# A change to a kernel

A Trainium2 kernel in raw Bass. Each change is traced through the code before it is run; then its result is given, and at the end why.

## The inputs

From the reference program:

~~~python
kernel_name = 'mk_vit_tower_d2_tok_img1024_r4_e45bf7'
~~~

The reference program's inputs, by name, type and shape:

~~~text
x: float32 [32, 3, 96, 96]
L0_tok_W_lin: float32 [256, 768]
L0_tok_b_lin: float32 [256]
L0_tok_class_token: float32 [1, 1, 256]
L0_tok_position_embeddings: float32 [1, 37, 256]
L0_attn_wq: float32 [16, 64, 256]
L0_attn_wk: float32 [16, 64, 256]
L0_attn_wv: float32 [16, 64, 256]
L0_attn_wo: float32 [256, 1024]
L0_ffn_w1: float32 [256, 1024]
L0_ffn_b1: float32 [1024]
L0_ffn_w2: float32 [1024, 256]
L0_ffn_b2: float32 [256]
L1_attn_Wq: float32 [256, 1024]
L1_attn_Wk: float32 [256, 1024]
L1_attn_Wv: float32 [256, 1024]
L1_attn_Wo: float32 [1024, 256]
L1_attn_bo: float32 [256]
L1_ffn_gate_weight: float32 [8, 256]
L1_ffn_w1: float32 [8, 1024, 256]
L1_ffn_b1: float32 [8, 1024]
L1_ffn_w2: float32 [8, 256, 1024]
L1_ffn_b2: float32 [8, 256]
~~~

## The kernel

This version passes the check below. Parts that the changes do not touch are left out, as marked.

~~~python
from contextlib import ExitStack
import concourse.bass as bass
from concourse import mybir
F32 = mybir.dt.float32
F32R = mybir.dt.float32r
BF16 = mybir.dt.bfloat16
I32 = mybir.dt.int32
ALU = mybir.AluOpType
ACT = mybir.ActivationFunctionType
AX_X = mybir.AxisListType.X
P = 128
B, C, IMG, PATCH = 32, 3, 96, 16
SIDE = IMG // PATCH
TOK = SIDE * SIDE + 1
D = 256
KD = D // P
KF = C * PATCH * PATCH // P
HEADS, DH = 16, 64
HD = HEADS * DH
KO = HD // P
FF = 1024
KH = FF // P
E = 8
TOPK = 4 * 256 * 6
NLOG = B * TOK * E
GI = 3
GW = GI * TOK + 1
NG = -(-B // GI)
NTOK = [min(GI, B - g * GI) * TOK for g in range(NG)]
T = (NG - 1) * GW + NTOK[-1]
GC = 3
CW = GC * GW
NC = -(-NG // GC)
CHUNKS = [(c * CW, min(CW, T - c * CW)) for c in range(NC)]
GROUPS = [list(range(c * GC, min((c + 1) * GC, NG))) for c in range(NC)]
QH = 4
NQ = HEADS // QH
QUADS = [(c, g, t) for c in range(NC) for g in GROUPS[c] for t in range(NQ)]
EPS = 1e-5
UNIT = 256.0
MAGIC = 1.5 * 2.0 ** 23
KNOT = 64.0
MAGIC_KNOT = MAGIC * KNOT
# ... lines 44 to 51 left out
S_B2M = S_B1M + E * KH
S_GATE = S_B2M + KD * E
S_END = S_GATE + KD * E
PIECE = KD * 1024
WSLOTS = 4
def vit_tower(nc, x, w_lin, weights, small, ident_in, mask_in, out):
    with ExitStack() as ctx:
        def sb(name, shape, dt=F32):
            return ctx.enter_context(nc.sbuf_tensor(name, shape, dt))
        def sem(name):
            return ctx.enter_context(nc.semaphore(name))
        h = sb("h", [P, KD, T])
        xn = sb("xn", [P, 2, KD, T], F32R)
        wslot = sb("wslot", [P, WSLOTS, 2, PIECE], F32R)
        raw = sb("raw", [P, 2, PIECE])
        hid = sb("hid", [P, 2, 2, KH * CW], F32R)
        work = sb("work", [P, HEADS, CW])
        vbuf = sb("vbuf", [P, 2, HD])
        probs = sb("probs", [P, 3, QH * GW])
        probsT = sb("probsT", [P, 2, QH * GW])
        xc = sb("xc", [P, 2, KD, CW])
        sq = sb("sq", [P, KD, CW])
        rs = sb("rs", [P, CW])
        rt = sb("rt", [P, CW])
        prm = sb("prm", [P, S_END])
# ... lines 77 to 79 left out
        gateR = sb("gateR", [P, 2, KD * E], F32R)
        ident = sb("ident", [P, P])
        identb = sb("identb", [P, P], BF16)
        maskf = sb("maskf", [P, 2, GW])
# ... lines 84 to 91 stand in the diff
        rsum = sb("rsum", [P, 4 * QH])
        logits = sb("logits", [P, NG * E])
        keys = sb("keys", [P, NG * E])
# ... lines 95 to 100 left out
        found = sb("found", [P, 1], I32)
        tryb = sb("tryb", [P, 1], I32)
        newb = sb("newb", [P, 1], I32)
        bank = {n: ctx.enter_context(nc.psum_tensor(n, [P, 512], F32))
                for n in ("D0", "D1", "S0", "S1", "T0", "T1", "O0", "O1")}
        BD = [bank["D0"], bank["D1"]]
        BS = [bank["S0"], bank["S1"]]
        BT = [bank["T0"], bank["T1"]]
        BO = [bank["O0"], bank["O1"]]
        BH = BD + BS
        small_in = sem("small_in")
        mats_in = sem("mats_in")
# ... lines 113 to 119 stand in the diff
        pool_line = sem("pool_line")
        consts = sem("consts")
        params = sem("params")
        masks = sem("masks")
        emb_mm = sem("emb_mm")
        h_set = sem("h_set")
        pads = sem("pads")
        ln_mean = [sem(f"ln_mean{n}") for n in range(4)]
        ln_xc = [sem(f"ln_xc{n}") for n in range(4)]
        ln_sq = [sem(f"ln_sq{n}") for n in range(4)]
        ln_var = [sem(f"ln_var{n}") for n in range(4)]
        ln_ln = [sem(f"ln_ln{n}") for n in range(4)]
        ln_rs = [sem(f"ln_rs{n}") for n in range(4)]
# ... lines 133 to 139 stand in the diff
        s_mm = [sem(f"s_mm{n}") for n in range(2)]
# ... lines 141 to 149 left out
        h_attn = [sem(f"h_attn{n}") for n in range(2)]
        ff1_mm = sem("ff1_mm")
        ff_t = sem("ff_t")
# ... lines 153 to 155 left out
        ff_knot = sem("ff_knot")
        ff_y0 = sem("ff_y0")
        ff_y1 = sem("ff_y1")
# ... lines 159 to 164 stand in the diff
        ff2_mm = sem("ff2_mm")
        ff2_ev = sem("ff2_ev")
        h_ff = sem("h_ff")
        log_mm = sem("log_mm")
# ... lines 169 to 172 left out
        gb_act = sem("gb_act")
# ... lines 174 to 177 left out
        m2_mm = sem("m2_mm")
        m_y = sem("m_y")
        h_moe = sem("h_moe")
        stored = sem("stored")
        FIRST_W = 1 + NC
        NSTART = FIRST_W + 2
        NPIECE = FIRST_W + len(weights)
        def piece_split(i):
            return (start_split, i + 1) if i < NSTART else (pool_split, i - NSTART + 1)
# ... lines 187 to 195 left out
        def place_free(i):
            if i < FIRST_W:
                return (emb_mm, KD * (i - 2)) if i >= 3 else None
            j = i - FIRST_W
            if j < WSLOTS - 1:
                return None
            return [(emb_mm, KD * NC),
                    (qk_mm[0], 16 * (NC - 1) + 8), (qk_mm[0], 16 * NC), (v_mm[0], 2 * NG), (out_mm[0], KD * NC),
                    (ff1_mm, KH * NC), (ff2_mm, KD * NC),
                    (qk_mm[1], 16 * (NC - 1) + 8), (qk_mm[1], 16 * NC), (v_mm[1], 2 * NG), (out_mm[1], KD * NC),
                    ][j - 3] if j < 14 else ((m1_mm, m2_mm)[j % 2], (KH, KD)[j % 2] * NC * ((j - 14) // 2 + 1))
        W_QKVO = [0, 6]
        W_FF, W_MOE = 4, 10
# ... lines 209 to 214 left out
        def cols(g):
            return slice(g * GW, g * GW + NTOK[g])
        def ff_bufs(s):
            w = CHUNKS[s // KH][1]
            return [work[:, 5 * (s % 3) + k, 0:w] for k in range(5)]
        def ff_pool_diff(pool, s):
# ... lines 221 to 226 stand in the diff
            nc.gpsimd.tensor_tensor(y0, y0, v, ALU.add).then_inc(ff_sum, 1)
        def moe_add(pool, e, c, dc):
            a, w = CHUNKS[c]
            j = (e * NC + c) * KD + dc
            pool.wait_ge(m_y, j + 1)
            if j >= KD * NC:
# ... lines 233 to 238 stand in the diff
            return work[:, 4 + j % 4, :]
        def moe_gate(e, c):
            return work[:, 8 + (e % 2) * NC + c, :]
        def heads_out(k, c, t, a, nt):
            m = QH * (t // 2)
# ... lines 244 to 249 stand in the diff
            sp.dma_start(prm[:, :], small).then_inc(small_in, 16)
            for i in range(NPIECE):
                if i >= 2:
                    sp.wait_ge(*piece_split(i - 2))
# ... lines 254 to 268 left out
            for c, (a, w) in enumerate(CHUNKS):
                sp.wait_ge(h_moe, KD * NC * (E - 1) + KD * (c + 1))
                sp.dma_start(out[:, :, a:a + w], h[:, :, a:a + w]).then_inc(stored, 16)
            sp.wait_ge(stored, 16 * NC)
        @block.gpsimd
# ... lines 274 to 326 stand in the diff
                        pe.wait_ge(h_set, KD * (c - 1) + dc + 1)
                    wl = [wslot[:, WSLOTS - 1, k, 0:KF * D].rearrange("p (a n) -> p a n", n=D) for k in range(2)]
                    split_products(pe, BD[dc][:, 0:w],
# ... lines 330 to 358 stand in the diff
                    a, w = CHUNKS[c]
                    pe.wait_ge(ln_out[n], c + 1)
                    for m in range(2 * KO):
                        j = 2 * KO * c + m
# ... lines 363 to 383 stand in the diff
                                       lambda i: normed(i, cols(g)),
                                       lambda i: [weight(v_w, k, HD)[:, i, half * 512:(half + 1) * 512]
                                                  for k in range(2)], KD, v_mm[l])
                def scores(q):
# ... lines 388 to 395 stand in the diff
                    pe.matmul(bank4, identb[0:nt, 0:nt], maskb[0:nt, l, :, 0:nt], start=True, stop=False,
                              skip_group_check=True)
                    r = DH * (t % 2)
                    for i, hd in enumerate(heads(t)):
                        mm = pe.matmul(BS[q % 2][0:nt, i * GW:i * GW + nt],
                                       work[r:r + DH, hd // 2, a:a + nt], work[r:r + DH, KO + hd // 2, a:a + nt],
                                       start=False, stop=(i == QH - 1), skip_group_check=True)
                    mm.then_inc(s_mm[l], 1)
                def transposes(q):
# ... lines 405 to 410 stand in the diff
                        mm = pe.transpose(BT[q % 2][0:nt, i * GW:i * GW + nt],
                                          probs[0:nt, q % 3, i * GW:i * GW + nt], ident[0:nt, 0:nt])
                    mm.then_inc(t_mm[l], 1)
# ... lines 414 to 439 left out
                for c in range(NC):
                    project_qk(c)
                    mine = [q for q in range(len(QUADS)) if QUADS[q][0] == c]
                    for q in mine + [mine[-1] + 1, mine[-1] + 2, mine[-1] + 3]:
# ... lines 444 to 448 left out
                            transposes(q - 2)
# ... lines 450 to 459 stand in the diff
                if c == 0:
                    wait_weight(pe, W_FF)
                for m in range(KH):
# ... lines 463 to 471 stand in the diff
                if c == 0:
                    wait_weight(pe, W_FF + 1)
                for dc in range(KD):
                    if c >= 1:
                        pe.wait_ge(ff2_ev, KD * (c - 1) + dc + 1)
# ... lines 477 to 497 stand in the diff
                          stop=True).then_inc(cnt_mm, 1)
            def moe_up(e, c):
                a, w = CHUNKS[c]
                if c == 0:
                    wait_weight(pe, W_MOE + 2 * e)
                for m in range(KH):
                    s = (e * NC + c) * KH + m
                    if s >= 4:
                        pe.wait_ge(m_gelu, s - 3)
# ... lines 507 to 515 stand in the diff
                    if j >= 2:
                        pe.wait_ge(gb_act, j - 1)
# ... lines 518 to 524 left out
            def moe_down(e, c):
# ... lines 526 to 530 left out
                for dc in range(KD):
                    if j >= 1:
                        pe.wait_ge(m_y, KD * (j - 1) + dc + 1)
# ... lines 534 to 544 stand in the diff
                    spread_gates(e)
                if n >= 1:
                    moe_down(*steps[n - 1])
            moe_down(*steps[-1])
        @block.scalar
        def _(act):
            done = [0]
            def link(ins):
                done[0] += 1
                ins.then_inc(act_line, 1)
                act.wait_ge(act_line, done[0])
            def high_part(i):
                act.wait_ge(raw_in[i % 2], 16 * (i // 2 + 1))
                if place_free(i):
                    act.wait_ge(*place_free(i))
                nc.scalar.activation(piece_place(i)[0], raw[:, i % 2, 0:piece_size(i)],
                                     ACT.Copy).then_inc(high_ready, 1)
            for i in range(FIRST_W):
# ... lines 563 to 592 stand in the diff
                        act.wait_ge(o_mm[l], NQ * (g - 1))
                    nc.scalar.activation(vbuf[0:NTOK[g], g % 2, 0:512], BD[0][0:NTOK[g], :],
                                         ACT.Copy).then_inc(v_act[l], 1)
# ... lines 596 to 607 left out
                def high_out(pair):
# ... lines 609 to 613 left out
                    nc.scalar.activation(heads_out(0, c, t, a, nt), out_pair(pair, nt),
# ... lines 615 to 620 stand in the diff
                            move_v(QUADS[q][1])
                        if q in mine:
# ... lines 623 to 633 stand in the diff
                if s >= 3:
                    act.wait_ge(ff_sum, s - 2)
                nc.scalar.activation(v, BH[s % 4][:, 0:CHUNKS[s // KH][1]], ACT.Identity,
                                     bias=b1u[:, s % KH:s % KH + 1], scale=UNIT).then_inc(ff_t, 1)
            def ff_shape(s):
# ... lines 639 to 644 left out
                nc.scalar.activation(v, v, ACT.Relu, scale=0.25).then_inc(ff_relu, 1)
# ... lines 646 to 663 stand in the diff
                    act.wait_ge(gb_mm, j + 1)
                    if e >= 2:
                        act.wait_ge(m_y, KD * ((e - 2) * NC + c + 1))
                    nc.scalar.activation(moe_gate(e, c)[:, 0:w], BT[j % 2][:, 0:w], ACT.Copy).then_inc(gb_act, 1)
            for s in range(E * NC * KH):
# ... lines 669 to 679 stand in the diff
            done = [0]
# ... lines 681 to 684 left out
            def link(ins):
                dve.wait_ge(dve_line, tick(ins))
# ... lines 687 to 705 left out
            def set_h(c):
                for dc in range(KD):
                    dve.wait_ge(emb_mm, KD * c + dc + 1)
                    for g in GROUPS[c]:
                        ni = NTOK[g] // TOK
                        a = g * GW - CHUNKS[c][0]
                        ins = nc.vector.tensor_tensor(
                            h[:, dc, cols(g)].rearrange("p (i n) -> p i n", n=TOK),
# ... lines 714 to 719 stand in the diff
            for c in range(NC):
# ... lines 721 to 726 stand in the diff
                for i in range(QH):
                    ins = nc.vector.tensor_copy(maskb[:, l, i, :], maskf[:, l, :])
            ins.then_inc(masks, 1)
# ... lines 730 to 766 stand in the diff
                        dve.wait_ge(o_mm[l], NQ * (g - 1))
                    nc.vector.tensor_copy(vbuf[0:NTOK[g], g % 2, 512:HD], BD[1][0:NTOK[g], :]).then_inc(v_dve[l], 1)
# ... lines 769 to 803 left out
                def add_out(c):
                    a, w = CHUNKS[c]
                    for dc in range(KD):
                        dve.wait_ge(out_mm[l], KD * c + dc + 1)
                        if l == 0:
                            ins = nc.vector.tensor_tensor(h[:, dc, a:a + w], BD[dc][:, 0:w], h[:, dc, a:a + w],
                                                          ALU.add)
                        else:
                            ins = nc.vector.scalar_tensor_tensor(
                                h[:, dc, a:a + w], BD[dc][:, 0:w], prm[:, S_BO + dc:S_BO + dc + 1],
# ... lines 814 to 820 stand in the diff
# ... lines 821 to 827 left out
# ... lines 828 to 838 stand in the diff
                dve.wait_ge(ff_t, s + 1)
                nc.vector.tensor_scalar(v, v, MAGIC, MAGIC, ALU.add, ALU.subtract).then_inc(ff_v, 1)
# ... lines 841 to 855 stand in the diff
                v, a, kn, y0, y1 = ff_bufs(s)
                c, m = s // KH, s % KH
                w = CHUNKS[c][1]
# ... lines 859 to 866 left out
            def ff_out(c):
                a, w = CHUNKS[c]
                for dc in range(KD):
                    dve.wait_ge(ff2_mm, KD * c + dc + 1)
                    t = rt[:, 0:w]
                    nc.vector.tensor_scalar(t, BO[dc][:, 0:w], b2u[:, dc:dc + 1], MAGIC, ALU.add,
                                            ALU.add).then_inc(ff2_ev, 1)
                    dve.wait_ge(ff2_ev, KD * c + dc + 1)
# ... lines 875 to 880 stand in the diff
                if s >= 1:
                    ff_interp(s - 1)
                if s < NS:
# ... lines 884 to 902 stand in the diff
                    link(nc.vector.tensor_scalar(tryb[:, :], found[:, :], 1 << bit, None, ALU.bitwise_or))
                src, than = (logits, 0.0) if i == 0 else (keys, tryb[:, 0:1].bitcast(F32))
                nc.vector.tensor_scalar(below[:, :], src[:, :], than, None, ALU.is_lt, ALU.add,
                                        accum_out=count[:, i % 2:i % 2 + 1]).then_inc(cnt_ready, 1)
                dve.wait_ge(cnt_mm, i + 1)
                total = BT[1][:, 0:1]
                if i == 0:
                    link(nc.vector.tensor_scalar(sign[:, :], total, TOPK / D, -2.0, ALU.is_ge, ALU.mult))
                    link(nc.vector.tensor_scalar(sign[:, :], sign[:, :], 1.0, None, ALU.add))
                    link(nc.vector.tensor_scalar(rank[:, :], sign[:, :], (2 * TOPK - NLOG - 1) / (2 * D),
                                                 (NLOG + 1) / (2 * D), ALU.mult, ALU.add))
                    for rows, a, b in ((NTOK[0], 0, full), (NTOK[-1], full, NG * E)):
                        link(nc.vector.tensor_scalar(keys[0:rows, a:b], logits[0:rows, a:b], sign[0:rows, 0:1],
                                                     None, ALU.mult))
                else:
                    link(nc.vector.tensor_scalar(newb[:, :], total, rank[:, 0:1], float(1 << bit), ALU.is_lt,
                                                 ALU.mult))
                    link(nc.vector.tensor_tensor(found[:, :], found[:, :], newb[:, :], ALU.bitwise_or))
            def gate():
                link(nc.vector.tensor_scalar(kth[:, :], found[:, :].bitcast(F32), sign[:, 0:1], None, ALU.mult))
                link(nc.vector.scalar_tensor_tensor(gates[0:NTOK[0], 0:full], logits[0:NTOK[0], 0:full],
                                                    kth[0:NTOK[0], 0:1], logits[0:NTOK[0], 0:full],
                                                    ALU.is_ge, ALU.mult))
                nc.vector.scalar_tensor_tensor(gates[0:NTOK[-1], full:], logits[0:NTOK[-1], full:],
                                               kth[0:NTOK[-1], 0:1], logits[0:NTOK[-1], full:],
                                               ALU.is_ge, ALU.mult).then_inc(gates_ready, 1)
            def moe_split(s):
# ... lines 930 to 933 left out
                if j >= 2:
                    dve.wait_ge(m2_mm, KD * (j - 1))
                high, low = (hid[:, j % 2, k, m * CW:m * CW + w] for k in range(2))
                nc.vector.tensor_copy(high, moe_g(s)[:, 0:w]).then_inc(m_high, 1)
# ... lines 938 to 962 stand in the diff
# ... lines 963 to 1007 left out
~~~

## The check

Each version is built for the chip and then run in the instruction-level simulator with its race detector on. The run must end, and the outputs must be finite and agree with the reference within bounds. A version can fail by a data race, a semaphore race, a deadlock, NaN or inf, wrong values, a read of memory that it has not written, or a refusal by the build. The simulator fills memory that was never written with NaN and refuses most reads of bytes that still belong to an earlier tile.

## Change 1, to the kernel above

~~~diff
--- before.py
+++ after.py
@@ -84,8 +84,8 @@
         maskb = sb("maskb", [P, 2, QH, GW], BF16)
         mean_w = sb("mean_w", [P, P])
         c_eps = sb("c_eps", [P, 1])
-        c_zero = sb("c_zero", [P, 1])
-        c_knot = sb("c_knot", [P, 1])
+        c_knot0 = sb("c_knot0", [P, 1])
+        c_knot1 = sb("c_knot1", [P, 1])
         negmax = sb("negmax", [P, 4 * QH])
         maxes = sb("maxes", [P, 4 * QH])
         sums = sb("sums", [P, 4 * QH])
@@ -113,7 +113,6 @@
         raw_in = [sem("raw_in0"), sem("raw_in1")]
         high_ready = sem("high_ready")
         start_split = sem("start_split")
-        pool_high = sem("pool_high")
         pool_split = sem("pool_split")
         dve_line = sem("dve_line")
         act_line = sem("act_line")
@@ -133,7 +132,6 @@
         ln_out = [sem(f"ln_out{n}") for n in range(4)]
         qk_mm = [sem(f"qk_mm{n}") for n in range(2)]
         qk_act = [sem(f"qk_act{n}") for n in range(2)]
-        qk_dve = [sem(f"qk_dve{n}") for n in range(2)]
         v_mm = [sem(f"v_mm{n}") for n in range(2)]
         v_act = [sem(f"v_act{n}") for n in range(2)]
         v_dve = [sem(f"v_dve{n}") for n in range(2)]
@@ -159,6 +157,7 @@
         ff_dy = sem("ff_dy")
         ff_frac = sem("ff_frac")
         ff_lin = sem("ff_lin")
+        y0_gated = sem("y0_gated")
         ff_q = sem("ff_q")
         ff_sum = sem("ff_sum")
         ff_hid = sem("ff_hid")
@@ -221,6 +220,9 @@
             v, a, kn, y0, y1 = ff_bufs(s)
             pool.wait_ge(ff_y1, s + 1)
             nc.gpsimd.tensor_tensor(y1, y1, y0, ALU.subtract).then_inc(ff_dy, 1)
+            pool.wait_ge(ff_dy, s + 1)
+            pool.wait_ge(ff_frac, s + 1)
+            nc.gpsimd.tensor_tensor(a, a, y1, ALU.mult).then_inc(ff_lin, 1)
         def ff_pool_sum(pool, s):
             v, a, kn, y0, y1 = ff_bufs(s)
             pool.wait_ge(ff_q, s + 1)
@@ -233,6 +235,17 @@
                 pool.wait_ge(h_moe, j - KD * NC + 1)
             nc.gpsimd.tensor_tensor(h[:, dc, a:a + w], h[:, dc, a:a + w], moe_y(j)[:, 0:w],
                                     ALU.add).then_inc(h_moe, 1)
+        def moe_first(pool, j):
+            c, dc = j // KD, j % KD
+            a, w = CHUNKS[c]
+            pool.wait_ge(gb_act, c + 1)
+            pool.wait_ge(m_y, j + 1)
+            y = moe_y0(j)[:, 0:w]
+            nc.gpsimd.tensor_tensor(y, y, moe_gate(0, c)[:, 0:w], ALU.mult).then_inc(y0_gated, 1)
+            pool.wait_ge(y0_gated, j + 1)
+            nc.gpsimd.tensor_tensor(h[:, dc, a:a + w], h[:, dc, a:a + w], y, ALU.add).then_inc(h_moe, 1)
+        def moe_y0(j):
+            return vbuf[:, j // 3, j % 3 * CW:(j % 3 + 1) * CW] if j < 6 else probs[:, j - 6, 0:CW]
         def moe_g(s):
             return work[:, s % 4, :]
         def moe_y(j):
@@ -244,6 +257,8 @@
             return hid[:, c % 2, k, :].rearrange("p (m n) -> p m n", n=CW)[:, m:m + QH, a:a + nt]
         def out_pair(pair, nt):
             return BO[pair % 2][:, 0:QH * GW].rearrange("p (m n) -> p m n", n=GW)[:, :, 0:nt]
+        def qk_sides(l, c):
+            return [(2 * l, 2), (2 * l, 3)] if c == 0 else [(2 * l + 1, c - 1)]
         block = ctx.enter_context(nc.Block())
         @block.sync
         def _(sp):
@@ -274,53 +289,55 @@
         def _(pool):
             nc.gpsimd.memset(mean_w[:, :], 1.0 / D).then_inc(consts, 1)
             nc.gpsimd.memset(c_eps[:, :], EPS).then_inc(consts, 1)
-            nc.gpsimd.memset(c_zero[:, :], 0.0).then_inc(consts, 1)
-            nc.gpsimd.memset(c_knot[:, :], -KNOT / UNIT).then_inc(consts, 1)
+            nc.gpsimd.memset(c_knot0[:, :], MAGIC_KNOT / UNIT).then_inc(consts, 1)
+            nc.gpsimd.memset(c_knot1[:, :], (MAGIC_KNOT - KNOT) / UNIT).then_inc(consts, 1)
             nc.gpsimd.memset(logits[:, :], BIG).then_inc(consts, 1)
             nc.gpsimd.memset(keys[:, :], BIG).then_inc(consts, 1)
             nc.gpsimd.memset(gates[:, :], 0.0).then_inc(consts, 1)
             def split(i):
-                pool.wait_ge(raw_in[i % 2], 16 * (i // 2 + 1))
-                if place_free(i):
-                    pool.wait_ge(*place_free(i))
+                pool.wait_ge(high_ready, i + 1)
                 high, low = piece_place(i)
-                nc.gpsimd.tensor_copy(high, raw[:, i % 2, :]).then_inc(pool_high, 1)
-                pool.wait_ge(pool_high, i - NSTART + 1)
                 nc.gpsimd.tensor_tensor(low, raw[:, i % 2, :], high.bitcast(F32),
                                         ALU.subtract).then_inc(pool_split, 1)
-            for i in range(NSTART, FIRST_W + 6):
+            for i in range(NSTART, FIRST_W + W_FF + 2):
                 split(i)
             for s in range(KH * NC + 1):
+                if s in (KH, 2 * KH):
+                    split(FIRST_W + W_FF + 2 + s // KH - 1)
                 if s >= 1:
                     ff_pool_sum(pool, s - 1)
                 if s < KH * NC:
                     ff_pool_diff(pool, s)
-            for i in range(FIRST_W + 6, FIRST_W + W_MOE + 4):
+            for i in range(FIRST_W + 8, FIRST_W + W_MOE + 4):
                 split(i)
-            for e in range(E):
+            for e in range(1, E):
                 for c in range(NC):
-                    if c == 0 and e >= 1 and e + 1 < E:
+                    if c == 0 and e + 1 < E:
                         for i in (2, 3):
                             split(FIRST_W + W_MOE + 2 * e + i)
+                    if e == 1 and c == 0:
+                        for j in range(KD * NC):
+                            moe_first(pool, j)
                     for dc in range(KD):
                         moe_add(pool, e, c, dc)
-        def split_products(pe, psum, w, xs, n, last_sem=None):
+        def split_products(pe, psum, w, xs, n, last_sem, between=None):
             k = 0
             for i in range(n):
                 (wh, wl), (xh, xl) = w(i), xs(i)
                 for a, b in ((wh, xh), (wh, xl), (wl, xh)):
                     mm = pe.matmul(psum, a, b, start=(k == 0), stop=(k == 3 * n - 1))
                     k += 1
-            if last_sem is not None:
-                mm.then_inc(last_sem, 1)
+                if between is not None and i == n // 2 - 1:
+                    between()
+            mm.then_inc(last_sem, 1)
         @block.tensor
         def _(pe):
             def hidden(slot, kk, a, w):
                 return [hid[:, slot, k, kk * CW + a:kk * CW + a + w] for k in range(2)]
             def normed(kk, sl):
                 return [xn[:, k, kk, sl] for k in range(2)]
-            pe.wait_ge(*piece_split(0))
-            for c, (a, w) in enumerate(CHUNKS):
+            def embed(c):
+                a, w = CHUNKS[c]
                 pe.wait_ge(*piece_split(1 + c))
                 for dc in range(KD):
                     if c >= 1:
@@ -330,29 +347,25 @@
                                    lambda i: [t[:, i, dc * P:(dc + 1) * P] for t in wl],
                                    lambda i: [hid[:, c % 2, k, i * w:(i + 1) * w] for k in range(2)],
                                    KF, emb_mm)
-            def layernorm(n, source, per):
-                if n == 0:
-                    pe.wait_ge(consts, 1)
-                def variance(c):
-                    a, w = CHUNKS[c]
-                    pe.wait_ge(ln_sq[n], c + 1)
-                    if c >= 2:
-                        pe.wait_ge(ln_rs[n], c - 1)
-                    for k in range(KD):
-                        mm = pe.matmul(BT[c % 2][:, 0:w], mean_w[:, :], sq[:, k, 0:w],
-                                       start=(k == 0), stop=(k == KD - 1))
-                    mm.then_inc(ln_var[n], 1)
-                for c, (a, w) in enumerate(CHUNKS):
-                    pe.wait_ge(source, per * (c + 1))
-                    if c >= 2:
-                        pe.wait_ge(ln_xc[n], c - 1)
-                    for k in range(KD):
-                        mm = pe.matmul(BS[c % 2][:, 0:w], mean_w[:, :], h[:, k, a:a + w],
-                                       start=(k == 0), stop=(k == KD - 1))
-                    mm.then_inc(ln_mean[n], 1)
-                    if c >= 1:
-                        variance(c - 1)
-                variance(NC - 1)
+            NORMED = [h_set, h_attn[0], h_ff, h_attn[1]]
+            def mean(n, c):
+                a, w = CHUNKS[c]
+                pe.wait_ge(NORMED[n], KD * (c + 1))
+                if c >= 1:
+                    pe.wait_ge(ln_xc[n], c)
+                for k in range(KD):
+                    mm = pe.matmul(BT[0][:, 0:w], mean_w[:, :], h[:, k, a:a + w],
+                                   start=(k == 0), stop=(k == KD - 1))
+                mm.then_inc(ln_mean[n], 1)
+            def variance(n, c):
+                a, w = CHUNKS[c]
+                pe.wait_ge(ln_sq[n], c + 1)
+                if c >= 1:
+                    pe.wait_ge(ln_out[n], c)
+                for k in range(KD):
+                    mm = pe.matmul(BT[1][:, 0:w], mean_w[:, :], sq[:, k, 0:w],
+                                   start=(k == 0), stop=(k == KD - 1))
+                mm.then_inc(ln_var[n], 1)
             def attention(l, n):
                 q_w, k_w, v_w, o_w = (W_QKVO[l] + i for i in range(4))
                 def project_qk(c):
@@ -363,21 +376,30 @@
                         wj = (q_w, k_w)[m // KO]
                         if c == 0 and m % KO == 0:
                             wait_weight(pe, wj)
-                        if j >= 2:
-                            pe.wait_ge((qk_act, qk_dve)[j % 2][l], j // 2)
-                        if m < 2 and c >= 1:
+                        if m >= 4:
+                            pe.wait_ge(qk_act[l], j - 3)
+                        elif m < 2 and c >= 1:
                             pe.wait_ge(h_attn[l], KD * (c - 1) + m + 1)
+                        elif m < 2 and l == 0:
+                            pe.wait_ge(h_set, KD * (NC - 1) + m + 1)
+                        elif l == 1 and c == 0:
+                            pe.wait_ge(ff_t, KH * NC - 3 + m)
                         mc = m % KO
-                        split_products(pe, BD[m % 2][:, 0:w],
+                        split_products(pe, BH[m % 4][:, 0:w],
                                        lambda i: [weight(wj, k, HD)[:, i, mc * P:(mc + 1) * P] for k in range(2)],
                                        lambda i: normed(i, slice(a, a + w)), KD, qk_mm[l])
+                        for k, side in enumerate(qk_sides(l, c)):
+                            if m == 8 * k:
+                                mean(*side)
+                            if m == 8 * k + 4:
+                                variance(*side)
                 def project_v(g):
                     if g == 0:
                         wait_weight(pe, v_w)
                     c = g // GC
                     for half in range(2):
                         if g % GC == 0:
-                            pe.wait_ge((qk_act, qk_dve)[half][l], KO * (c + 1))
+                            pe.wait_ge(qk_act[l], 2 * KO * (c + 1))
                         else:
                             pe.wait_ge((v_act, v_dve)[half][l], g)
                         split_products(pe, BD[half][0:NTOK[g], :],
@@ -388,8 +410,7 @@
                     c, g, t = QUADS[q]
                     nt, a = NTOK[g], g * GW - CHUNKS[c][0]
                     if t == 0 and g % GC == 0:
-                        pe.wait_ge(qk_act[l], KO * (c + 1))
-                        pe.wait_ge(qk_dve[l], KO * (c + 1))
+                        pe.wait_ge(qk_act[l], 2 * KO * (c + 1))
                     if q >= 2:
                         pe.wait_ge(s_exp[l], QH * (q - 1))
                     bank4 = BS[q % 2][0:nt, 0:QH * GW].rearrange("p (h n) -> p h n", h=QH)[:, :, 0:nt]
@@ -405,6 +426,8 @@
                     c, g, t = QUADS[q]
                     nt = NTOK[g]
                     pe.wait_ge(p_norm[l], q + 1)
+                    if t == 0 and g % GC == 0:
+                        pe.wait_ge(ln_out[qk_sides(l, c)[-1][0]], qk_sides(l, c)[-1][1] + 1)
                     if q >= 2:
                         pe.wait_ge(t_dve[l], q - 1)
                     for i in range(QH):
@@ -450,10 +473,18 @@
                         if q - 3 in mine:
                             values(q - 3)
                     project_out(c)
-            layernorm(0, h_set, KD)
+            pe.wait_ge(*piece_split(0))
+            embed(0)
+            embed(1)
+            pe.wait_ge(consts, 1)
+            mean(0, 0)
+            embed(2)
+            variance(0, 0)
+            mean(0, 1)
+            embed(3)
+            variance(0, 1)
             pe.wait_ge(masks, 2)
             attention(0, 0)
-            layernorm(1, h_attn[0], KD)
             def ff_up(c):
                 a, w = CHUNKS[c]
                 pe.wait_ge(ln_out[1], c + 1)
@@ -463,9 +494,17 @@
                     s = KH * c + m
                     if s >= 4:
                         pe.wait_ge(ff_t, s - 3)
+                    elif s < 2:
+                        pe.wait_ge(h_attn[0], KD * (NC - 1) + s + 1)
                     split_products(pe, BH[s % 4][:, 0:w],
                                    lambda i: [weight(W_FF, k, FF)[:, i, m * P:(m + 1) * P] for k in range(2)],
                                    lambda i: normed(i, slice(a, a + w)), KD, ff1_mm)
+                    if c == 0 and m == 0:
+                        mean(1, 3)
+                    if c == 0 and m == 4:
+                        variance(1, 3)
+                    if c >= 2 and m == 5:
+                        mean(2, c - 2)
             def ff_down(c):
                 a, w = CHUNKS[c]
                 pe.wait_ge(ff_hid, KH * (c + 1))
@@ -477,21 +516,23 @@
                     split_products(pe, BO[dc][:, 0:w],
                                    lambda i: [weight(W_FF + 1, k, D)[:, i, dc * P:(dc + 1) * P] for k in range(2)],
                                    lambda i: hidden(c % 2, i, 0, w), KH, ff2_mm)
+                    if c >= 1 and c <= 2 and dc == 0:
+                        variance(2, c - 1)
             for c in range(NC):
                 ff_up(c)
                 if c >= 1:
                     ff_down(c - 1)
             ff_down(NC - 1)
-            layernorm(2, h_ff, KD)
             attention(1, 2)
-            layernorm(3, h_attn[1], KD)
-            pe.wait_ge(params, 5)
-            for g in range(NG):
-                pe.wait_ge(ln_out[3], g // GC + 1)
-                split_products(pe, BO[0][0:NTOK[g], g * E:(g + 1) * E],
-                               lambda i: normed(i, cols(g)),
-                               lambda i: [gateR[:, k, i * E:(i + 1) * E] for k in range(2)], KD,
-                               log_mm)
+            mean(3, 3)
+            def router():
+                pe.wait_ge(params, 5)
+                for g in range(NG):
+                    pe.wait_ge(ln_out[3], g // GC + 1)
+                    split_products(pe, BO[0][0:NTOK[g], g * E:(g + 1) * E],
+                                   lambda i: normed(i, cols(g)),
+                                   lambda i: [gateR[:, k, i * E:(i + 1) * E] for k in range(2)], KD,
+                                   log_mm)
             def sum_counts(i):
                 pe.wait_ge(cnt_ready, i + 1)
                 pe.matmul(BT[1][:, 0:1], mean_w[:, :], count[:, i % 2:i % 2 + 1], start=True,
@@ -507,9 +548,10 @@
                     split_products(pe, BH[s % 4][:, 0:w],
                                    lambda i: [weight(W_MOE + 2 * e, k, FF)[:, i, m * P:(m + 1) * P] for k in range(2)],
                                    lambda i: normed(i, slice(a, a + w)), KD, m1_mm)
-                    if s < 16:
-                        sum_counts(2 * s)
-                        sum_counts(2 * s + 1)
+                    if s == 4:
+                        variance(3, 3)
+                    if m % 2 and 1 <= e * NC + c <= 4:
+                        sum_counts(8 * (e * NC + c - 1) + m // 2)
             def spread_gates(e):
                 for c, (a, w) in enumerate(CHUNKS):
                     j = e * NC + c
@@ -534,11 +576,16 @@
                     split_products(pe, BO[dc][:, 0:w],
                                    lambda i: [weight(W_MOE + 2 * e + 1, k, D)[:, i, dc * P:(dc + 1) * P]
                                               for k in range(2)],
-                                   lambda i: hidden(j % 2, i, 0, w), KH, m2_mm)
+                                   lambda i: hidden(j % 2, i, 0, w), KH, m2_mm,
+                                   between=(lambda: sum_counts(8 * j + 4 + 2 * dc)) if e == 0 else None)
+                    if e == 0:
+                        sum_counts(8 * j + 5 + 2 * dc)
             steps = [(e, c) for e in range(E) for c in range(NC)]
             for n, (e, c) in enumerate(steps):
                 moe_up(e, c)
-                if n == 1:
+                if n == 0:
+                    router()
+                if n == NC + 1:
                     pe.wait_ge(gates_ready, 1)
                     spread_gates(0)
                 if c == 1 and e >= 1:
@@ -563,30 +610,32 @@
                 high_part(i)
             act.wait_ge(consts, 7)
             act.wait_ge(small_in, 16)
-            def layernorm(n):
-                def square(c):
-                    w = CHUNKS[c][1]
-                    act.wait_ge(ln_xc[n], c + 1)
-                    if c >= 1:
-                        act.wait_ge(ln_var[n], c)
-                    nc.scalar.activation(sq[:, :, 0:w], xc[:, c % 2, :, 0:w], ACT.Square).then_inc(ln_sq[n], 1)
-                square(0)
-                for c, (a, w) in enumerate(CHUNKS):
-                    act.wait_ge(ln_var[n], c + 1)
-                    if c >= 1:
-                        act.wait_ge(ln_out[n], c)
-                    nc.scalar.activation(rt[:, 0:w], BT[c % 2][:, 0:w], ACT.Ln,
-                                         bias=c_eps[:, 0:1]).then_inc(ln_ln[n], 1)
-                    act.wait_ge(ln_ln[n], c + 1)
-                    nc.scalar.activation(rs[:, 0:w], rt[:, 0:w], ACT.Exp, scale=-0.5).then_inc(ln_rs[n], 1)
-                    if c + 1 < NC:
-                        square(c + 1)
+            def square(n, c):
+                w = CHUNKS[c][1]
+                act.wait_ge(ln_xc[n], c + 1)
+                if c >= 1:
+                    act.wait_ge(ln_var[n], c)
+                nc.scalar.activation(sq[:, :, 0:w], xc[:, c % 2, :, 0:w], ACT.Square).then_inc(ln_sq[n], 1)
+            def inv_root(n, c):
+                w = CHUNKS[c][1]
+                act.wait_ge(ln_var[n], c + 1)
+                if c >= 1:
+                    act.wait_ge(ln_out[n], c)
+                nc.scalar.activation(rt[:, 0:w], BT[1][:, 0:w], ACT.Ln,
+                                     bias=c_eps[:, 0:1]).then_inc(ln_ln[n], 1)
+                act.wait_ge(ln_ln[n], c + 1)
+                nc.scalar.activation(rs[:, 0:w], rt[:, 0:w], ACT.Exp, scale=-0.5).then_inc(ln_rs[n], 1)
             def attention(l):
                 def move_q(c):
                     w = CHUNKS[c][1]
-                    for m in range(0, 2 * KO, 2):
+                    for m in range(2 * KO):
                         act.wait_ge(qk_mm[l], 2 * KO * c + m + 1)
-                        nc.scalar.activation(work[:, m, 0:w], BD[0][:, 0:w], ACT.Copy).then_inc(qk_act[l], 1)
+                        nc.scalar.activation(work[:, m, 0:w], BH[m % 4][:, 0:w], ACT.Copy).then_inc(qk_act[l], 1)
+                        for k, side in enumerate(qk_sides(l, c)):
+                            if m == 8 * k + 2:
+                                square(*side)
+                            if m == 8 * k + 5:
+                                inv_root(*side)
                 def move_v(g):
                     act.wait_ge(v_mm[l], 2 * g + 1)
                     if g >= 2:
@@ -615,6 +664,9 @@
                                          ACT.Copy).then_inc(o_high[l], 1)
                 for c in range(NC):
                     move_q(c)
+                    if c == NC - 1:
+                        high_part(FIRST_W + W_QKVO[l] + 4)
+                        high_part(FIRST_W + W_QKVO[l] + 5)
                     mine = [q for q in range(len(QUADS)) if QUADS[q][0] == c]
                     for q in mine + [mine[-1] + 1, mine[-1] + 2, mine[-1] + 3]:
                         if q in mine and QUADS[q][2] == 0:
@@ -623,11 +675,13 @@
                             exps(q)
                         if q - 3 in mine and q % 2 == 0:
                             high_out((q - 3) // 2)
-            layernorm(0)
-            for i in range(FIRST_W, NSTART):
+            square(0, 0)
+            inv_root(0, 0)
+            square(0, 1)
+            inv_root(0, 1)
+            for i in range(FIRST_W, FIRST_W + 4):
                 high_part(i)
             attention(0)
-            layernorm(1)
             def ff_load(s):
                 v, a, kn, y0, y1 = ff_bufs(s)
                 act.wait_ge(ff1_mm, s + 1)
@@ -646,18 +700,29 @@
             def ff_knots(s):
                 v, a, kn, y0, y1 = ff_bufs(s)
                 act.wait_ge(ff_knot, s + 1)
-                nc.scalar.activation(y0, kn, ACT.Gelu, scale=-1.0 / UNIT).then_inc(ff_y0, 1)
-                nc.scalar.activation(y1, kn, ACT.Gelu, bias=c_knot[:, 0:1], scale=-1.0 / UNIT).then_inc(ff_y1, 1)
+                nc.scalar.activation(y0, kn, ACT.Gelu, bias=c_knot0[:, 0:1], scale=-1.0 / UNIT).then_inc(ff_y0, 1)
+                nc.scalar.activation(y1, kn, ACT.Gelu, bias=c_knot1[:, 0:1], scale=-1.0 / UNIT).then_inc(ff_y1, 1)
             NS = KH * NC
             ff_load(0)
+            square(1, 3)
             for s in range(NS):
                 ff_shape(s)
                 if s + 1 < NS:
                     ff_load(s + 1)
                 ff_knots(s)
-            layernorm(2)
+                if s == 3:
+                    inv_root(1, 3)
+                if s % KH == 1 and s // KH in (1, 2):
+                    high_part(FIRST_W + W_FF + 1 + s // KH)
+                if s % KH == 7 and s // KH >= 2:
+                    square(2, s // KH - 2)
+                if s % KH == 1 and s // KH == 3:
+                    inv_root(2, 0)
+            inv_root(2, 1)
+            for i in (8, 9):
+                high_part(FIRST_W + i)
             attention(1)
-            layernorm(3)
+            square(3, 3)
             def spread(e):
                 for c, (a, w) in enumerate(CHUNKS):
                     j = e * NC + c
@@ -669,11 +734,19 @@
                 e, c, m = s // (NC * KH), s // KH % NC, s % KH
                 w = CHUNKS[c][1]
                 act.wait_ge(m1_mm, s + 1)
+                if s == 6:
+                    inv_root(3, 3)
+                if s in (10, 12):
+                    high_part(FIRST_W + W_MOE + s // 2 - 3)
+                if e >= 1 and e + 1 < E and c == 0 and m in (1, 4):
+                    high_part(FIRST_W + W_MOE + 2 * e + 2 + m // 4)
                 if s >= 4:
                     act.wait_ge(m_hid, s - 3)
                 nc.scalar.activation(moe_g(s)[:, 0:w], BH[s % 4][:, 0:w], ACT.Gelu_apprx_tanh,
                                      bias=prm[:, S_B1M + e * KH + m:S_B1M + e * KH + m + 1]).then_inc(m_gelu, 1)
-                if c == 1 and m == KH - 1:
+                if c == 1 and m == KH - 1 and e >= 1:
+                    if e == 1:
+                        spread(0)
                     spread(e)
         @block.vector
         def _(dve):
@@ -714,6 +787,26 @@
                             BD[dc][:, a:a + NTOK[g]].rearrange("p (i n) -> p i n", n=TOK),
                             addT[:, dc:dc + 1, :].to_broadcast([P, ni, TOK]), ALU.add)
                     ins.then_inc(h_set, 1)
+            def center(n, c):
+                a, w = CHUNKS[c]
+                dve.wait_ge(ln_mean[n], c + 1)
+                mean = BT[0][:, 0:w].rearrange("p (a n) -> p a n", a=1).to_broadcast([P, KD, w])
+                nc.vector.tensor_tensor(xc[:, c % 2, :, 0:w], h[:, :, a:a + w], mean,
+                                        ALU.subtract).then_inc(ln_xc[n], 1)
+            def finish(n, c):
+                a, w = CHUNKS[c]
+                dve.wait_ge(ln_rs[n], c + 1)
+                r, t = rs[:, 0:w], rt[:, 0:w]
+                link(nc.vector.tensor_tensor(t, r, r, ALU.mult))
+                link(nc.vector.scalar_tensor_tensor(t, BT[1][:, 0:w], EPS, t, ALU.add, ALU.mult))
+                link(nc.vector.tensor_scalar(t, t, -0.5, 1.5, ALU.mult, ALU.add))
+                link(nc.vector.tensor_tensor(r, t, r, ALU.mult))
+                x2 = xc[:, c % 2, :, 0:w]
+                rb = rs[:, 0:w].rearrange("p (a n) -> p a n", a=1).to_broadcast([P, KD, w])
+                link(nc.vector.tensor_tensor(x2, x2, rb, ALU.mult))
+                link(nc.vector.tensor_copy(xn[:, 0, :, a:a + w], x2))
+                nc.vector.tensor_tensor(xn[:, 1, :, a:a + w], x2, xn[:, 0, :, a:a + w].bitcast(F32),
+                                        ALU.subtract).then_inc(ln_out[n], 1)
             low_part(0)
             low_part(1)
             dve.wait_ge(params, 3)
@@ -721,6 +814,10 @@
                 if c + 2 < FIRST_W:
                     low_part(c + 2)
                 set_h(c)
+                if c >= 1 and c <= 2:
+                    center(0, c - 1)
+                if c >= 2:
+                    finish(0, c - 2)
             dve.wait_ge(mats_in, 32)
             nc.vector.tensor_copy(identb[:, :], ident[:, :]).then_inc(masks, 1)
             for l in range(2):
@@ -730,37 +827,7 @@
             dve.wait_ge(emb_mm, KD * NC)
             nc.vector.memset(hid[:, :, :, :].rearrange("p s k (m n) -> p (s k m) n", n=GW)[:, :, GW - 1:GW].bitcast(F32),
                              0.0).then_inc(pads, 1)
-            def layernorm(n):
-                def center(c):
-                    a, w = CHUNKS[c]
-                    dve.wait_ge(ln_mean[n], c + 1)
-                    if c >= 2:
-                        dve.wait_ge(ln_out[n], c - 1)
-                    mean = BS[c % 2][:, 0:w].rearrange("p (a n) -> p a n", a=1).to_broadcast([P, KD, w])
-                    nc.vector.tensor_tensor(xc[:, c % 2, :, 0:w], h[:, :, a:a + w], mean,
-                                            ALU.subtract).then_inc(ln_xc[n], 1)
-                center(0)
-                for c, (a, w) in enumerate(CHUNKS):
-                    if c + 1 < NC:
-                        center(c + 1)
-                    dve.wait_ge(ln_rs[n], c + 1)
-                    r, t = rs[:, 0:w], rt[:, 0:w]
-                    link(nc.vector.tensor_tensor(t, r, r, ALU.mult))
-                    link(nc.vector.scalar_tensor_tensor(t, BT[c % 2][:, 0:w], EPS, t, ALU.add, ALU.mult))
-                    link(nc.vector.tensor_scalar(t, t, -0.5, 1.5, ALU.mult, ALU.add))
-                    link(nc.vector.tensor_tensor(r, t, r, ALU.mult))
-                    x2 = xc[:, c % 2, :, 0:w]
-                    rb = rs[:, 0:w].rearrange("p (a n) -> p a n", a=1).to_broadcast([P, KD, w])
-                    link(nc.vector.tensor_tensor(x2, x2, rb, ALU.mult))
-                    link(nc.vector.tensor_copy(xn[:, 0, :, a:a + w], x2))
-                    nc.vector.tensor_tensor(xn[:, 1, :, a:a + w], x2, xn[:, 0, :, a:a + w].bitcast(F32),
-                                            ALU.subtract).then_inc(ln_out[n], 1)
             def attention(l):
-                def move_k(c):
-                    w = CHUNKS[c][1]
-                    for m in range(1, 2 * KO, 2):
-                        dve.wait_ge(qk_mm[l], 2 * KO * c + m + 1)
-                        nc.vector.tensor_copy(work[:, m, 0:w], BD[1][:, 0:w]).then_inc(qk_dve[l], 1)
                 def move_v(g):
                     dve.wait_ge(v_mm[l], 2 * g + 2)
                     if g >= 2:
@@ -814,7 +881,9 @@
                                 h[:, dc, a:a + w], ALU.add, ALU.add)
                         ins.then_inc(h_attn[l], 1)
                 for c in range(NC):
-                    move_k(c)
+                    for side in qk_sides(l, c):
+                        center(*side)
+                        finish(*side)
                     mine = [q for q in range(len(QUADS)) if QUADS[q][0] == c]
                     for q in mine + [mine[-1] + 1, mine[-1] + 2, mine[-1] + 3]:
                         if q in mine and QUADS[q][2] == 0:
@@ -828,11 +897,9 @@
                         if q - 3 in mine and q % 2 == 0:
                             low_out((q - 3) // 2)
                     add_out(c)
-            layernorm(0)
             for i in range(FIRST_W, NSTART):
                 low_part(i)
             attention(0)
-            layernorm(1)
             NS = KH * NC
             def ff_round(s):
                 v = ff_bufs(s)[0]
@@ -841,15 +908,11 @@
             def ff_find(s):
                 v, a, kn, y0, y1 = ff_bufs(s)
                 dve.wait_ge(ff_abs, s + 1)
-                link(nc.vector.tensor_scalar(a, a, 16 * KNOT, (KNOT - 1) / 2, ALU.min, ALU.subtract))
-                nc.vector.tensor_scalar(kn, a, MAGIC_KNOT, MAGIC_KNOT, ALU.add, ALU.subtract).then_inc(ff_knot, 1)
+                nc.vector.tensor_scalar(kn, a, -(KNOT - 1) / 2, MAGIC_KNOT, ALU.add, ALU.add).then_inc(ff_knot, 1)
                 dve.wait_ge(ff_knot, s + 1)
-                nc.vector.tensor_tensor(a, kn, a, ALU.subtract).then_inc(ff_frac, 1)
+                nc.vector.scalar_tensor_tensor(a, kn, MAGIC_KNOT, a, ALU.subtract, ALU.subtract).then_inc(ff_frac, 1)
             def ff_interp(s):
                 v, a, kn, y0, y1 = ff_bufs(s)
-                dve.wait_ge(ff_dy, s + 1)
-                dve.wait_ge(ff_frac, s + 1)
-                nc.vector.scalar_tensor_tensor(a, a, -(KNOT - 1) / 2, y1, ALU.add, ALU.mult).then_inc(ff_lin, 1)
                 dve.wait_ge(ff_lin, s + 1)
                 nc.vector.scalar_tensor_tensor(y0, y0, KNOT, a, ALU.mult, ALU.subtract).then_inc(ff_q, 1)
             def ff_store(s):
@@ -875,6 +938,7 @@
                     link(nc.vector.tensor_scalar(t, t, MAGIC, 1.0 / UNIT, ALU.subtract, ALU.mult))
                     nc.vector.tensor_tensor(h[:, dc, a:a + w], h[:, dc, a:a + w], t, ALU.add).then_inc(h_ff, 1)
                     dve.wait_ge(h_ff, KD * c + dc + 1)
+            center(1, 3)
             for s in range(NS + 1):
                 if s < NS:
                     ff_round(s)
@@ -884,19 +948,26 @@
                     ff_find(s)
                 if s >= 1:
                     ff_store(s - 1)
-                if s >= 2 * KH and s % KH == 2:
+                if s == 4:
+                    finish(1, 3)
+                if 2 * KH <= s < NS and s % KH == 2:
                     ff_out(s // KH - 2)
+                if 2 * KH <= s < NS and s % KH == 7:
+                    center(2, s // KH - 2)
+                if s == 3 * KH + 2:
+                    finish(2, 0)
+            finish(2, 1)
             ff_out(NC - 2)
             ff_out(NC - 1)
-            layernorm(2)
             attention(1)
-            layernorm(3)
+            center(3, 3)
             full = (NG - 1) * E
-            dve.wait_ge(log_mm, NG)
-            dve.wait_ge(consts, 7)
-            link(nc.vector.tensor_copy(logits[0:NTOK[0], 0:full], BO[0][0:NTOK[0], 0:full]))
-            link(nc.vector.tensor_copy(logits[0:NTOK[-1], full:], BO[0][0:NTOK[-1], full:NG * E]))
-            link(nc.vector.memset(found[:, :], 0))
+            def start_search():
+                dve.wait_ge(log_mm, NG)
+                dve.wait_ge(consts, 7)
+                link(nc.vector.tensor_copy(logits[0:NTOK[0], 0:full], BO[0][0:NTOK[0], 0:full]))
+                link(nc.vector.tensor_copy(logits[0:NTOK[-1], full:], BO[0][0:NTOK[-1], full:NG * E]))
+                link(nc.vector.memset(found[:, :], 0))
             def search(i):
                 if i > 0:
                     bit = 31 - i
@@ -938,25 +1009,41 @@
                 dve.wait_ge(m_high, s + 1)
                 nc.vector.tensor_tensor(low, moe_g(s)[:, 0:w], high.bitcast(F32), ALU.subtract).then_inc(m_hid, 1)
             def moe_out(e, c):
+                for dc in range(KD):
+                    moe_out1(e, c, dc)
+            def moe_out1(e, c, dc):
                 w = CHUNKS[c][1]
-                for dc in range(KD):
+                if True:
                     j = (e * NC + c) * KD + dc
                     dve.wait_ge(m2_mm, j + 1)
+                    if e == 0:
+                        nc.vector.tensor_scalar(moe_y0(j)[:, 0:w], BO[dc][:, 0:w],
+                                                prm[:, S_B2M + dc * E:S_B2M + dc * E + 1], None,
+                                                ALU.add).then_inc(m_y, 1)
+                        return
                     dve.wait_ge(gb_act, e * NC + c + 1)
-                    if j >= 4:
-                        dve.wait_ge(h_moe, j - 3)
+                    dve.wait_ge(h_moe, max(j - 3, 1))
                     nc.vector.scalar_tensor_tensor(
                         moe_y(j)[:, 0:w], BO[dc][:, 0:w], prm[:, S_B2M + dc * E + e:S_B2M + dc * E + e + 1],
                         moe_gate(e, c)[:, 0:w], ALU.add, ALU.mult).then_inc(m_y, 1)
             steps = [(e, c) for e in range(E) for c in range(NC)]
             for s in range(E * NC * KH):
-                if s < 16:
-                    search(2 * s)
-                    search(2 * s + 1)
-                if s == 15:
-                    gate()
+                n, m = s // KH, s % KH
                 moe_split(s)
-                if s % KH == 4 and s >= 2 * KH:
+                if s == 5:
+                    finish(3, 3)
+                if s == KH - 1:
+                    start_search()
+                if m % 2 and 1 <= n <= 4:
+                    search(8 * (n - 1) + m // 2)
+                if m == KH - 1 and 1 <= n <= 4:
+                    for i in range(4, 8):
+                        search(8 * (n - 1) + i)
+                        if i % 2:
+                            moe_out1(*steps[n - 1], (i - 4) // 2)
+                    if n == 4:
+                        gate()
+                if s % KH == 4 and s >= (NC + 2) * KH:
                     moe_out(*steps[s // KH - 2])
             moe_out(*steps[-2])
             moe_out(*steps[-1])
~~~

### Trace

Step 1. Hunks in order.
- Constants: `c_zero`, `c_knot` become `c_knot0`, `c_knot1`. Semaphores `pool_high` and `qk_dve` go; `y0_gated` comes.
- Pool helpers: `ff_pool_diff` gains the `ff_lin` product; `moe_first` and `moe_y0` (vbuf, probs) are new; so is `qk_sides`.
- Pool body: `split(i)` waits `high_ready` and makes only the low part; two splits move inside the FF loop.
- PE: `split_products` gets `between`. `layernorm` breaks into `mean` (BT[0]) and `variance` (BT[1]), placed inside embed, `project_qk`, FF and MoE. Q/K banks become BH[m % 4]. The router and `sum_counts` move.
- ACT: moves all Q/K; `square`, `inv_root` and `high_part` are interleaved with attention, FF and MoE.
- DVE: `center` and `finish` are interleaved; `ff_find` and `ff_interp` are reworked; search is spread over MoE steps; `moe_out1` is new.

Step 2. Sizes. GW = 112, CW = 336, NG = 11, NC = 4, chunk widths 336, 336, 336, 186. FIRST_W = 5, NSTART = 7, KH = 8. `moe_y0`: j % 3 = 2 ends at 1008 of 1024 in vbuf; probs rows hold 448 against 336. Both fit.

Step 3. Is the order of `high_ready` increments the order of pieces? ACT issues 0..4, then 5..8, then 9 and 10 in attention 0 (5+0+4, 5+0+5), then 11 and 12 in FF (`FIRST_W + W_FF + 1 + s // KH` for s = 9 and 17), then 13, 14, then 15, 16 in attention 1, then 17, 18 at s = 10, 12, then 19, 20 up to 29, 30. Pool takes 7..10, then 11 and 12 in FF, then 13..18, then 19..30. The counts agree, so `high_ready >= i + 1` names piece i.

Step 4. Embed phase. PE: embed(0), embed(1), mean(0,0), embed(2), variance(0,0), mean(0,1), embed(3), variance(0,1). DVE: at c = 1 center(0,0) waits `ln_mean` 1, which mean(0,0) gives after `h_set` 2. At c = 2 low_part(4) precedes center(0,1), so embed(3) can later find piece 4. finish(0,0) waits `ln_rs` 1 from ACT, whose high_part(4) needs `emb_mm` 4, met by embed(1). No cycle here.

Step 5. Attention 0, c = 0: sides (0,2) and (0,3). PE mean at m = 0, variance at m = 4; ACT square after m = 2, inv_root after m = 5. PE's m = 4 product waits `qk_act` 1, m = 6 waits 3; square needs `ln_xc` 3, which DVE supplies from center(0,2). variance(0,2) waits `ln_out` 2, from finish(0,1). At m = 8 mean(0,3) waits `ln_xc` 3. All are reachable.
Do BT[0] and BT[1] clash with transposes? Transposes at the first group wait `ln_out` of the last side, so finish has read BT[1]. For a later chunk, m = 0 waits `h_attn`, which lies behind the previous chunk's transposes and copies. Ordered.

Step 6. BS in `project_qk`: m = 2, 3 write S0 and S1. At c >= 1 they follow m = 0, 1, which waited for `h_attn` of the former chunk, beyond its exps. At l = 0, c = 0 the embed used only BD. Ordered.

Step 7. High parts in attention 0. At c = 3 pieces 9 and 10 need `qk_mm[0]` 56 and 64, both reached by then. Raw for 9 needs split(7), and for 10 split(8); Pool does them with `high_ready` 8 and 9. Pool then does 9 and 10. When FF starts `high_ready` stands at 11.

Step 8. FF start. PE at m = 0 issues mean(1,3); DVE center(1,3) and ACT square(1,3) answer. variance(1,3) comes at m = 4, inv_root(1,3) after ACT trip 3, finish(1,3) at DVE trip 4. It closes, since ff_load(4) needs only `ff_sum` 2 and `ff1_mm` 5, which PE's product at m = 4 gives before variance(1,3).

Step 9. Can Pool's split inside the FF loop be served? Pool trip s = 8 begins:
`if s in (KH, 2 * KH): split(FIRST_W + W_FF + 2 + s // KH - 1)`
This is split(11), which first does `pool.wait_ge(high_ready, i + 1)`, so `high_ready >= 12`. Only after it comes `ff_pool_sum(pool, 7)`. Trips 0 to 7 ran the sums 0 to 6, so `ff_sum` is 7 at this point.

Step 10. The twelfth `high_ready` is high_part(11). ACT issues it at the end of trip s = 9: `if s % KH == 1 and s // KH in (1, 2)`. Before it, the same trip runs ff_shape(9), then `ff_load(s + 1)` = ff_load(10), then ff_knots(9). ff_load contains `if s >= 3: act.wait_ge(ff_sum, s - 2)`, hence `ff_sum >= 8`.
`ff_sum` 8 is the increment of ff_pool_sum(7), standing behind split(11) on Pool. So Pool waits for ACT's high_part(11), and ACT cannot pass ff_load(10) until Pool's sum 7.

Step 11. Is there a way out? Might ACT stop even earlier? ff_load(9) needs `ff_sum` 7, which is met. ff_shape(9) works on data loaded by ff_load(9), while ff_pool_diff(8) is also behind split(11), so ff_interp(8) on DVE waits `ff_lin` 9 as well. Either way ACT gets no further than ff_load(10). Could another instruction raise `high_ready` or `ff_sum`? The printed increments are in high_part and ff_pool_sum only, and step 3's counts leave no spare increment. Before the change split made its own high part on Pool from raw, with no need of ACT; that independence is what was lost. The same pattern stands at s = 16 with split(12) and ff_load(18), needing `ff_sum` 16.

Step 12. Remaining places, briefly. Knots: `kn` keeps MAGIC_KNOT and the bias MAGIC_KNOT / UNIT takes it off in a single-rounding multiply-add, as the Trainium skill's ScalarE page states for scale and bias. MoE: moe_first waits `m_y` j+1 and `gb_act` c+1; moe_out1 for e >= 1 waits `h_moe`. Neither phase is reached.

Step 13. No earlier race was found in embed or attention 0. The cycle of steps 9 and 10 depends on in-order queues and fixed counts, not on timing, so it is certain on every schedule. The forecast is a hang in the FF phase, Pool at split(11) and ACT at ff_load(10).

Verdict before the run: it deadlocks (chance of passing: 3 in 100).

### Result

The version deadlocked.

~~~text
DeadlockException: Deadlock detected!
simulate(): machine quiescent with 44 timeline(s) still parked — deadlock:
  core 0 I-11499: parked on SemWait { wait: SyncWait { sync_type: semaphore, id: 189, ant_name: Some("ff_sum"), wait_mode: sem_ge_imm, wait_value: Some(8), wait_reg: None }, receive_overhead_ns: 7 }
  core 0 I-196: parked on SemWait { wait: SyncWait { sync_type: semaphore, id: 104, ant_name: Some("high_ready"), wait_mode: sem_ge_imm, wait_value: Some(12), wait_reg: None }, receive_overhead_ns: 35 }
[cut]
~~~

## Trying a fix

Steps 9 and 10: Pool's I-196 waits for `high_ready` 12, the other for `ff_sum` 8; the rest is cut. ACT's in-order waits repeat the slip: `ff_load(24)` stands before `square(2, 0)`, and `high_part(20)` before gelus that `m2_mm` 8 needs. Moving each keeps the split of work.

~~~diff
--- before.py
+++ after.py
@@ -303,5 +303,5 @@
                 split(i)
             for s in range(KH * NC + 1):
-                if s in (KH, 2 * KH):
+                if s in (KH + 1, 2 * KH + 1):
                     split(FIRST_W + W_FF + 2 + s // KH - 1)
                 if s >= 1:
@@ -708,4 +708,6 @@
             for s in range(NS):
                 ff_shape(s)
+                if s % KH == 7 and s // KH >= 2:
+                    square(2, s // KH - 2)
                 if s + 1 < NS:
                     ff_load(s + 1)
@@ -715,6 +717,4 @@
                 if s % KH == 1 and s // KH in (1, 2):
                     high_part(FIRST_W + W_FF + 1 + s // KH)
-                if s % KH == 7 and s // KH >= 2:
-                    square(2, s // KH - 2)
                 if s % KH == 1 and s // KH == 3:
                     inv_root(2, 0)
@@ -739,6 +739,6 @@
                 if s in (10, 12):
                     high_part(FIRST_W + W_MOE + s // 2 - 3)
-                if e >= 1 and e + 1 < E and c == 0 and m in (1, 4):
-                    high_part(FIRST_W + W_MOE + 2 * e + 2 + m // 4)
+                if e >= 1 and e + 1 < E and c <= 1 and m == 1:
+                    high_part(FIRST_W + W_MOE + 2 * e + 2 + c)
                 if s >= 4:
                     act.wait_ge(m_hid, s - 3)
~~~

Pool now ends trip 8 before `split(11)`, so `ff_sum` 8 and `ff_lin` 9 exist. `square(2, 0)` needs only DVE's trip 23, and it frees `variance(2, 0)` before `ff_load(24)`. `high_part(20)` at c = 1 follows all of `moe_down(0, 3)`, while the order of pieces stays. The risk is a left-out wait or a race in the FF or MoE phase that the hang hid; the printed counts close. Chance of passing: 77 in 100.

The patched version passed the check.

The run confirms that the three moved places together end the hang; none was tried alone, and the patched version was not run on a chip. The patch cures the fault. Among the orderings it adds, ACT now meets `square(2, 0)`'s wait before `ff_load(24)`. `variance(2, 0)` could instead follow m = 0 in `ff_up(3)`; that was not tried. The try's MoE cycle rests on a guess at the waits left out of `moe_split`.

## Why change 1 failed

The deciding rule comes from the code: each engine meets its waits in program order, and no other printed line raises `high_ready` or `ff_sum`. In the passing kernel Pool made its own high part, and pieces 11 and up were split only after the FF loop.

The same rule covers the places that the first hang hid. A side task put into a loop may wait only for work that needs nothing placed after it on its own engine. Before the change `layernorm(2)` stood after the whole FF loop, so `variance(2, 0)` could not hold back `ff_up(3)`. In MoE, Pool waited for a free place, so ACT's gelus went on.

A chip would hang too (not run), since its engines meet the same waits; the Trainium skill's page on debugging hangs lists unsatisfiable semaphore waits as a cause.

The trace in hindsight. The forecast was right, by the real cause. Steps 9 and 10 decided it. Step 12's "Neither phase is reached" is false for the knots: they belong to the FF loop, whose early trips did run. It holds for MoE.

Steps 11 and 13 also place ACT's stop at ff_load(10), and this is likely one call too late. `ff_store(7)` stands in DVE's trip 8, before ff_round(9). Its body is left out, but it must take the sum that `ff_sum` 8 announces. DVE would then stop there, never reach step 11's ff_interp(8), and leave ACT's ff_shape(9) without the rounded data. The reported wait for `ff_sum` 8 fits ff_store(7) as well as ff_load(10), since the message names no engine. Either way high_part(11) lies behind Pool's sum 7, so the cause and the cure stay the same. The recounted order of pieces in step 3, the `ff_sum` of 7 in step 9, and the second cycle of step 11 (split(12) against ff_load(18), `ff_sum` 15 against 16) all hold; the patched version does not have that second cycle. The result settles that embed and attention 0 end.

Step 12 stopped short of further cycles, which no run showed by themselves. In one, variance(2,0) in ff_down(1) waits `ln_sq` 1, while square(2,0) at ACT trip 23 follows ff_load(24), which needs `ff1_mm` 25 from ff_up(3), behind ff_down(1) on PE. Another is likely in MoE (the waits of `moe_split` are not printed): at e = 1, c = 0, m = 4 ACT's high_part(20) waits `m2_mm` 8 from moe_down(0,3), behind moe_up(1,0) on PE, whose sum_counts(26) at m = 5 needs a DVE search that follows moe_split(36) and so ACT's gelu of that same trip. The patched version puts the square ahead of ff_load(24) and that high part at c = 1.

To carry over. When a split between two engines is moved into a pipelined loop, write down for that trip what each engine has already signalled before its new wait, including loads issued one trip ahead, and check that the awaited increment does not lie, directly or through another engine, behind a wait for something that this engine does only later.
